# DLRM tower: Gram matrices in plain fp32, dense features folded into the pairs tensors, and a loop pipelined one block deep across PE, ACT and DVE

A Trainium2 kernel in raw Bass, reviewed for correctness before it was run.

## The reference

~~~python
import numpy as np
import jax
import jax.numpy as jnp
def _softmax(x, axis=-1):
    return jax.nn.softmax(x, axis=axis)
def _gelu(x):
    return jax.nn.gelu(x, approximate=True)
def _silu(x):
    return jax.nn.silu(x)
def _sigmoid(x):
    return jax.nn.sigmoid(x)
def _layernorm(x, axis=-1, eps=1e-05):
    m = jnp.mean(x, axis=axis, keepdims=True)
    v = jnp.var(x, axis=axis, keepdims=True)
    return (x - m) / jnp.sqrt(v + eps)
def _scatter_add(tgt, idx, src, axis=0):
    return tgt.at[idx].add(src)
def _segment_sum(src, seg, n):
    return jax.ops.segment_sum(src, seg, n)
kernel_name = 'mk_dlrm_tower_d1_rec_r8_55c258'
def setup_inputs(seed: int=0):
    np.random.seed(seed)
    _w = jnp.asarray
    def _rec_inputs():
        import jax
        import jax.numpy as jnp
        _tk = jax.random.key(seed)
        ids = jnp.stack([jax.random.randint(jax.random.fold_in(_tk, 200 + f), (2048,), 0, v, jnp.int32) for f, v in enumerate([12500, 1250, 1000, 12500, 1250, 1250, 1000, 125000, 1000, 1000, 12500, 1000, 1250, 1000, 12500, 1000, 1250, 1000, 12500, 1000, 1000, 12500, 12500, 12500, 1250, 1250])], axis=1)
        tbl_0 = 0.05 * jax.random.normal(jax.random.fold_in(_tk, 500 + 0), (12500, 128), jnp.float32)
        tbl_1 = 0.05 * jax.random.normal(jax.random.fold_in(_tk, 500 + 1), (1250, 128), jnp.float32)
        tbl_2 = 0.05 * jax.random.normal(jax.random.fold_in(_tk, 500 + 2), (1000, 128), jnp.float32)
        tbl_3 = 0.05 * jax.random.normal(jax.random.fold_in(_tk, 500 + 3), (12500, 128), jnp.float32)
        tbl_4 = 0.05 * jax.random.normal(jax.random.fold_in(_tk, 500 + 4), (1250, 128), jnp.float32)
        tbl_5 = 0.05 * jax.random.normal(jax.random.fold_in(_tk, 500 + 5), (1250, 128), jnp.float32)
        tbl_6 = 0.05 * jax.random.normal(jax.random.fold_in(_tk, 500 + 6), (1000, 128), jnp.float32)
        tbl_7 = 0.05 * jax.random.normal(jax.random.fold_in(_tk, 500 + 7), (125000, 128), jnp.float32)
        tbl_8 = 0.05 * jax.random.normal(jax.random.fold_in(_tk, 500 + 8), (1000, 128), jnp.float32)
        tbl_9 = 0.05 * jax.random.normal(jax.random.fold_in(_tk, 500 + 9), (1000, 128), jnp.float32)
        tbl_10 = 0.05 * jax.random.normal(jax.random.fold_in(_tk, 500 + 10), (12500, 128), jnp.float32)
        tbl_11 = 0.05 * jax.random.normal(jax.random.fold_in(_tk, 500 + 11), (1000, 128), jnp.float32)
        tbl_12 = 0.05 * jax.random.normal(jax.random.fold_in(_tk, 500 + 12), (1250, 128), jnp.float32)
        tbl_13 = 0.05 * jax.random.normal(jax.random.fold_in(_tk, 500 + 13), (1000, 128), jnp.float32)
        tbl_14 = 0.05 * jax.random.normal(jax.random.fold_in(_tk, 500 + 14), (12500, 128), jnp.float32)
        tbl_15 = 0.05 * jax.random.normal(jax.random.fold_in(_tk, 500 + 15), (1000, 128), jnp.float32)
        tbl_16 = 0.05 * jax.random.normal(jax.random.fold_in(_tk, 500 + 16), (1250, 128), jnp.float32)
        tbl_17 = 0.05 * jax.random.normal(jax.random.fold_in(_tk, 500 + 17), (1000, 128), jnp.float32)
        tbl_18 = 0.05 * jax.random.normal(jax.random.fold_in(_tk, 500 + 18), (12500, 128), jnp.float32)
        tbl_19 = 0.05 * jax.random.normal(jax.random.fold_in(_tk, 500 + 19), (1000, 128), jnp.float32)
        tbl_20 = 0.05 * jax.random.normal(jax.random.fold_in(_tk, 500 + 20), (1000, 128), jnp.float32)
        tbl_21 = 0.05 * jax.random.normal(jax.random.fold_in(_tk, 500 + 21), (12500, 128), jnp.float32)
        tbl_22 = 0.05 * jax.random.normal(jax.random.fold_in(_tk, 500 + 22), (12500, 128), jnp.float32)
        tbl_23 = 0.05 * jax.random.normal(jax.random.fold_in(_tk, 500 + 23), (12500, 128), jnp.float32)
        tbl_24 = 0.05 * jax.random.normal(jax.random.fold_in(_tk, 500 + 24), (1250, 128), jnp.float32)
        tbl_25 = 0.05 * jax.random.normal(jax.random.fold_in(_tk, 500 + 25), (1250, 128), jnp.float32)
        _rk = jax.random.fold_in(_tk, 7)
        r_dense_features = -0.000520686 + 1.00062 * jax.random.normal(jax.random.fold_in(_rk, 101), (2048, 128), jnp.float32)
        W_top1 = 0.0405887 * jax.random.normal(jax.random.fold_in(_tk, 801), (607, 512), jnp.float32)
        W_top2 = 0.0441942 * jax.random.normal(jax.random.fold_in(_tk, 802), (512, 256), jnp.float32)
        W_top3 = 0.0625 * jax.random.normal(jax.random.fold_in(_tk, 803), (256, 1), jnp.float32)
        b_top1 = jnp.zeros((512,), jnp.float32)
        b_top2 = jnp.zeros((256,), jnp.float32)
        return (r_dense_features, ids, tbl_0, tbl_1, tbl_2, tbl_3, tbl_4, tbl_5, tbl_6, tbl_7, tbl_8, tbl_9, tbl_10, tbl_11, tbl_12, tbl_13, tbl_14, tbl_15, tbl_16, tbl_17, tbl_18, tbl_19, tbl_20, tbl_21, tbl_22, tbl_23, tbl_24, tbl_25, W_top1, b_top1, W_top2, b_top2, W_top3)
    r_dense_features, ids, tbl_0, tbl_1, tbl_2, tbl_3, tbl_4, tbl_5, tbl_6, tbl_7, tbl_8, tbl_9, tbl_10, tbl_11, tbl_12, tbl_13, tbl_14, tbl_15, tbl_16, tbl_17, tbl_18, tbl_19, tbl_20, tbl_21, tbl_22, tbl_23, tbl_24, tbl_25, W_top1, b_top1, W_top2, b_top2, W_top3 = _rec_inputs()
    def _L0_rec_setup():
        import jax, jax.numpy as jnp
        import numpy as np
        NUM_SPARSE = 26
        EMBED_DIM = 128
        BATCH = 2048
        key = jax.random.key(seed)
        k1, k2 = jax.random.split(key)
        dense_features = jax.random.normal(k1, (BATCH, EMBED_DIM), dtype=jnp.float32)
        sparse_features = jax.random.normal(k2, (BATCH, NUM_SPARSE, EMBED_DIM), dtype=jnp.float32)
        return {'dense_features': dense_features, 'sparse_features': sparse_features}
    _L0_rec_all = _L0_rec_setup()
    _L0_rec_in = {k: v for k, v in _L0_rec_all.items() if k in ()}
    del _L0_rec_all
    return {'r_dense_features': r_dense_features, 'ids': ids, 'tbl_0': tbl_0, 'tbl_1': tbl_1, 'tbl_2': tbl_2, 'tbl_3': tbl_3, 'tbl_4': tbl_4, 'tbl_5': tbl_5, 'tbl_6': tbl_6, 'tbl_7': tbl_7, 'tbl_8': tbl_8, 'tbl_9': tbl_9, 'tbl_10': tbl_10, 'tbl_11': tbl_11, 'tbl_12': tbl_12, 'tbl_13': tbl_13, 'tbl_14': tbl_14, 'tbl_15': tbl_15, 'tbl_16': tbl_16, 'tbl_17': tbl_17, 'tbl_18': tbl_18, 'tbl_19': tbl_19, 'tbl_20': tbl_20, 'tbl_21': tbl_21, 'tbl_22': tbl_22, 'tbl_23': tbl_23, 'tbl_24': tbl_24, 'tbl_25': tbl_25, 'W_top1': W_top1, 'b_top1': b_top1, 'W_top2': W_top2, 'b_top2': b_top2, 'W_top3': W_top3}
def reference(r_dense_features, ids, tbl_0, tbl_1, tbl_2, tbl_3, tbl_4, tbl_5, tbl_6, tbl_7, tbl_8, tbl_9, tbl_10, tbl_11, tbl_12, tbl_13, tbl_14, tbl_15, tbl_16, tbl_17, tbl_18, tbl_19, tbl_20, tbl_21, tbl_22, tbl_23, tbl_24, tbl_25, W_top1, b_top1, W_top2, b_top2, W_top3):
    import jax
    import jax.numpy as jnp
    def _L0_rec_ref(dense_features, sparse_features):
        import jax, jax.numpy as jnp
        import numpy as np
        NUM_SPARSE = 26
        EMBED_DIM = 128
        BATCH = 2048
        F = NUM_SPARSE + 1
        combined = jnp.concatenate([dense_features[:, None, :], sparse_features], axis=1)
        interactions = jnp.einsum('bfd,bgd->bfg', combined, combined)
        iu, ju = jnp.triu_indices(F, k=1)
        interactions_flat = interactions[:, iu, ju]
        return jnp.concatenate([dense_features, interactions_flat], axis=1)
    e = jnp.stack([tbl_0[ids[:, 0]], tbl_1[ids[:, 1]], tbl_2[ids[:, 2]], tbl_3[ids[:, 3]], tbl_4[ids[:, 4]], tbl_5[ids[:, 5]], tbl_6[ids[:, 6]], tbl_7[ids[:, 7]], tbl_8[ids[:, 8]], tbl_9[ids[:, 9]], tbl_10[ids[:, 10]], tbl_11[ids[:, 11]], tbl_12[ids[:, 12]], tbl_13[ids[:, 13]], tbl_14[ids[:, 14]], tbl_15[ids[:, 15]], tbl_16[ids[:, 16]], tbl_17[ids[:, 17]], tbl_18[ids[:, 18]], tbl_19[ids[:, 19]], tbl_20[ids[:, 20]], tbl_21[ids[:, 21]], tbl_22[ids[:, 22]], tbl_23[ids[:, 23]], tbl_24[ids[:, 24]], tbl_25[ids[:, 25]]], axis=1)
    z = _L0_rec_ref(r_dense_features, e)
    z = z.reshape(z.shape[0], -1)
    h = jnp.concatenate([z, r_dense_features], axis=1)
    h = jnp.maximum(h @ W_top1 + b_top1, 0.0)
    h = jnp.maximum(h @ W_top2 + b_top2, 0.0)
    y = h @ W_top3
    return y
_drawn_inputs = setup_inputs
def setup_inputs(seed=0):
    import zlib
    import numpy as np
    out = dict(_drawn_inputs(seed))
    spreads = {'b_top1': (0.0, 0.1), 'b_top2': (0.0, 0.1)}
    factors = {}
    for name, (base, spread) in spreads.items():
        noise = np.random.default_rng([zlib.crc32(name.encode()), seed]).standard_normal(out[name].shape)
        drawn = base * np.exp(spread * noise) if base else spread * noise
        out[name] = jnp.asarray(drawn.astype(out[name].dtype))
    for name, factor in factors.items():
        out[name] = (out[name] * factor).astype(out[name].dtype)
    return out
~~~

## The kernel before

This version passed the check below.

~~~python
import concourse.bass as bass
from concourse import mybir
from contextlib import ExitStack
F32 = mybir.dt.float32
F32R = mybir.dt.float32r
I32 = mybir.dt.int32
ALU = mybir.AluOpType
ACT = mybir.ActivationFunctionType
P = 128
TABLES = 26
FEATS = TABLES + 1
SLOTS = 28
WIDE = 32
TILES = 16
BLOCKS = TILES // 2
QUAD = 4
QUADS = SLOTS // QUAD
GROUP = 4
BATCH = 4
BATCHES = P // (GROUP * BATCH)
COLS = SLOTS // GROUP
HALF = P // GROUP
H1, H2 = 512, 256
K1, K2 = H1 // P, H2 // P
N = 2 * P
def dlrm(nc, x, ids, tables, w_dense, w_pairs, b1, w2, b2, w3, y):
    x_v = x.rearrange("(p t) d -> p t d", t=TILES)
    ids_v = ids.rearrange("(p t) f -> p t f", t=TILES)
    ctx = ExitStack()
    with ctx:
        def sb(name, shape, dt=F32):
            return ctx.enter_context(nc.sbuf_tensor(name, shape, dt))
        def pb(name, shape):
            return ctx.enter_context(nc.psum_tensor(name, shape, F32))
        def sem(name):
            return ctx.enter_context(nc.semaphore(name))
        idx = [sb(f"idx{i}", [P, TABLES], I32) for i in range(2)]
        rows = [sb(f"rows{i}", [P, FEATS, P]) for i in range(2)]
        et_hi = [sb(f"et_hi{i}", [P, P, WIDE], F32R) for i in range(2)]
        et_lo = [sb(f"et_lo{i}", [P, P, WIDE], F32R) for i in range(2)]
        xt_hi = sb("xt_hi", [P, GROUP, 2, HALF], F32R)
        xt_lo = sb("xt_lo", [P, GROUP, 2, HALF], F32R)
        gram = sb("gram", [P, SLOTS, 2 * HALF])
        pairs = sb("pairs", [P, GROUP, COLS, 2 * HALF])
        pairs_hi = sb("pairs_hi", [P, GROUP, COLS, 2 * HALF], F32R)
        pairs_lo = sb("pairs_lo", [P, GROUP, COLS, 2 * HALF], F32R)
        h1 = sb("h1", [P, K1, N])
        h2 = sb("h2", [P, K2, 2, P])
        y_sb = sb("y_sb", [P, TILES])
        w1 = sb("w1", [P, COLS + 2, H1])
        w1_hi = sb("w1_hi", [P, COLS + 1, H1], F32R)
        w1_lo = sb("w1_lo", [P, COLS + 1, H1], F32R)
        w2_sb = sb("w2_sb", [P, K1, H2])
        w3_sb = sb("w3_sb", [P, K2])
        b1_sb = sb("b1_sb", [P, K1])
        b2_sb = sb("b2_sb", [P, K2])
        ident = sb("ident", [P, P])
        ps_t = [pb(f"ps_t{i}", [P, QUAD, P]) for i in range(2)]
        ps_g = [pb(f"ps_g{i}", [P, BATCH * GROUP * SLOTS + 64]) for i in range(2)]
        ps_1 = pb("ps_1", [P, K1, N])
        ps_2 = pb("ps_2", [P, K2, N])
        ps_y = pb("ps_y", [P, 512])
        weights_in = sem("weights_in")
        ident_ready = sem("ident_ready")
        zeros_ready = sem("zeros_ready")
        w1_steps = sem("w1_steps")
        idx_in = [sem(f"idx_in{i}") for i in range(2)]
        x_in = [sem(f"x_in{i}") for i in range(2)]
        gathered = [[sem(f"gathered{i}_{q}") for q in range(QUADS)] for i in range(2)]
        transposed = sem("transposed")
        hi_ready = sem("hi_ready")
        lo_ready = sem("lo_ready")
        gram_ready = sem("gram_ready")
        gram_dve = sem("gram_dve")
        gram_act = sem("gram_act")
        pairs_in = [sem(f"pairs_in{i}") for i in range(GROUP)]
        pairs_hi_ready = sem("pairs_hi_ready")
        pairs_lo_ready = sem("pairs_lo_ready")
        layer1 = sem("layer1")
        h1_ready = sem("h1_ready")
        layer2 = sem("layer2")
        h2_ready = sem("h2_ready")
        layer3 = sem("layer3")
        y_ready = sem("y_ready")
        y_out = sem("y_out")
        def quad(q):
            return range(QUAD * q, min(QUAD * q + QUAD, FEATS))
        def quad_slots(t, q):
            return t[:, :, QUAD * q:QUAD * q + len(quad(q))].rearrange("p b f -> p f b")
        def stationary(t, g):
            return t[:, GROUP * g:GROUP * (g + 1), :].rearrange("p b f -> p (b f)")
        def moving(t, g):
            return t[:, GROUP * g:GROUP * (g + 1), 0:SLOTS]
        def strip_out(par, m, i):
            s0 = HALF * par + BATCH * m
            return gram[32 * i:32 * i + 32, :, s0:s0 + BATCH].rearrange("p g s -> p s g")
        def strip_in(m, i):
            a = ps_g[m % 2][32 * i:32 * i + 32, 0:BATCH * GROUP * SLOTS]
            return a.rearrange("p (s c g) -> p s c g", s=BATCH, c=GROUP)[:, :, i, :]
        block = ctx.enter_context(nc.Block())
        @block.sync
        def _(sp):
            def load_tile(par, tile):
                sp.dma_start(idx[par][:, :], ids_v[:, bass.ds(tile, 1), :].rearrange("p t f -> p (t f)")).then_inc(idx_in[par], 16)
                sp.dma_start(rows[par][:, 0, :], x_v[:, bass.ds(tile, 1), :].rearrange("p t d -> p (t d)")).then_inc(x_in[par], 16)
            def move_pairs(n):
                for i in range(GROUP):
                    sp.wait_ge(gram_dve if i < 2 else gram_act, 2 * BATCHES * (n + 1))
                    for j in range(GROUP):
                        sp.dma_start(pairs[32 * j:32 * j + 32, i, :, :],
                                     gram[32 * i:32 * i + 32, COLS * j:COLS * (j + 1), :]).then_inc(pairs_in[i], 16)
            load_tile(0, 0)
            load_tile(1, 1)
            sp.dma_start(w1[:, 0:COLS, :], w_pairs).then_inc(weights_in, 16)
            sp.dma_start(w1[:, COLS:COLS + 2, :], w_dense).then_inc(weights_in, 16)
            sp.dma_start(w2_sb[:, :, :], w2.rearrange("(k p) n -> p k n", p=P)).then_inc(weights_in, 16)
            sp.dma_start(b1_sb[:, :], b1).then_inc(weights_in, 16)
            sp.dma_start(b2_sb[:, :], b2).then_inc(weights_in, 16)
            sp.dma_start(w3_sb[:, :], w3).then_inc(weights_in, 16)
            with sp.Fori(0, BLOCKS - 1) as n:
                for par in range(2):
                    sp.wait_ge(transposed, 2 * QUADS * n + QUADS * (par + 1))
                    load_tile(par, 2 * n + 2 + par)
                move_pairs(n)
            move_pairs(BLOCKS - 1)
            sp.wait_ge(y_ready, BLOCKS + 1)
            sp.dma_start(y.rearrange("(p t) o -> p (t o)", t=TILES), y_sb[:, :]).then_inc(y_out, 16)
            sp.wait_ge(y_out, 16)
        @block.gpsimd
        def _(pool):
            pool.memset(ident[:, :], 0.0).then_inc(ident_ready, 1)
            pool.wait_ge(ident_ready, 1)
            pool.affine_select(out=ident[:, :], in_=ident[:, :], compare_op=ALU.not_equal, fill=1.0,
                               base=0, pattern=[[-1, P]], channel_multiplier=1).then_inc(ident_ready, 1)
            def gather_tile(par, uses, freed):
                pool.wait_ge(idx_in[par], 16 * uses)
                pool.nop(nofuse=True)
                for q in range(QUADS):
                    if freed is not None:
                        pool.wait_ge(transposed, freed + q + 1)
                        pool.nop(nofuse=True)
                    for f in quad(q):
                        if f:
                            pool.indirect_dma_start(
                                rows[par][:, f, :], None, tables[f - 1],
                                bass.IndirectOffsetOnAxis(idx[par][:, f - 1:f], 0)).then_inc(gathered[par][q], 16)
            for par in range(2):
                gather_tile(par, 1, None)
            with pool.Fori(0, BLOCKS - 1) as m:
                for par in range(2):
                    gather_tile(par, m + 2, 2 * QUADS * m + QUADS * par)
        @block.tensor
        def _(pe):
            pe.wait_ge(ident_ready, 2)
            pe.wait_ge(zeros_ready, 4)
            pe.wait_ge(w1_steps, 3)
            pe.wait_ge(weights_in, 6 * 16)
            with pe.Fori(0, BLOCKS) as n:
                for par in range(2):
                    for q in range(QUADS):
                        done = QUADS * par + q
                        if q == 0:
                            pe.wait_ge(x_in[par], 16 * (n + 1))
                        pe.wait_ge(gathered[par][q], 16 * (len(quad(q)) - (q == 0)) * (n + 1))
                        if done >= 2:
                            pe.wait_ge(lo_ready, 2 * QUADS * n + done - 1)
                        for f in quad(q):
                            last = nc.tensor.transpose(ps_t[done % 2][:, f % QUAD, :], rows[par][:, f, :], ident[:, :])
                        last.then_inc(transposed, 1)
                    pe.wait_ge(lo_ready, 2 * QUADS * n + QUADS * (par + 1))
                    for m in range(BATCHES):
                        done = BATCHES * par + m
                        if done >= 2:
                            pe.wait_ge(gram_dve, 2 * BATCHES * n + done - 1)
                            pe.wait_ge(gram_act, 2 * BATCHES * n + done - 1)
                        for s in range(BATCH):
                            g = BATCH * m + s
                            out = ps_g[done % 2][:, GROUP * SLOTS * s:GROUP * SLOTS * (s + 1)]
                            nc.tensor.matmul(out, stationary(et_hi[par], g), moving(et_hi[par], g), start=True, stop=False)
                            nc.tensor.matmul(out, stationary(et_hi[par], g), moving(et_lo[par], g), start=False, stop=False)
                            last = nc.tensor.matmul(out, stationary(et_lo[par], g), moving(et_hi[par], g), start=False, stop=True)
                        last.then_inc(gram_ready, 1)
                pe.wait_ge(pairs_lo_ready, GROUP * (n + 1))
                for h in range(K1):
                    hc = slice(P * h, P * h + P)
                    for k in range(COLS + 1):
                        if k < COLS:
                            hi, lo = pairs_hi[:, :, k, :], pairs_lo[:, :, k, :]
                        else:
                            hi = xt_hi[:, :, :, :].rearrange("p i t s -> p (i t s)")
                            lo = xt_lo[:, :, :, :].rearrange("p i t s -> p (i t s)")
                        nc.tensor.matmul(ps_1[:, h, :], w1_hi[:, k, hc], hi, start=(k == 0), stop=False)
                        nc.tensor.matmul(ps_1[:, h, :], w1_hi[:, k, hc], lo, start=False, stop=False)
                        last = nc.tensor.matmul(ps_1[:, h, :], w1_lo[:, k, hc], hi, start=False, stop=(k == COLS))
                    if h % 2:
                        last.then_inc(layer1, 1)
                pe.wait_ge(h1_ready, K1 * (n + 1))
                for h in range(K2):
                    for k in range(K1):
                        last = nc.tensor.matmul(ps_2[:, h, :], w2_sb[:, k, P * h:P * h + P], h1[:, k, :],
                                                start=(k == 0), stop=(k == K1 - 1))
                last.then_inc(layer2, 1)
                pe.wait_ge(h2_ready, K2 * (n + 1))
                pe.wait_ge(y_ready, n + 1)
                for t in range(2):
                    for k in range(K2):
                        last = nc.tensor.matmul(ps_y[:, t:t + 1], h2[:, k, t, :], w3_sb[:, k:k + 1], start=(k == 0), stop=(k == K2 - 1))
                last.then_inc(layer3, 1)
        @block.scalar
        def _(act):
            act.wait_ge(w1_steps, 1)
            nc.scalar.copy(w1_hi[:, :, :], w1[:, 0:COLS + 1, :]).then_inc(w1_steps, 1)
            with act.Fori(0, BLOCKS) as n:
                for par in range(2):
                    for q in range(QUADS):
                        act.wait_ge(transposed, 2 * QUADS * n + QUADS * par + q + 1)
                        bank = ps_t[(QUADS * par + q) % 2]
                        if q == 0:
                            nc.scalar.copy(xt_hi[:, :, par, :], bank[:, 0, :].rearrange("p (s i) -> p i s", i=GROUP))
                        nc.scalar.copy(quad_slots(et_hi[par], q), bank[:, 0:len(quad(q)), :]).then_inc(hi_ready, 1)
                    for m in range(BATCHES):
                        act.wait_ge(gram_ready, 2 * BATCHES * n + BATCHES * par + m + 1)
                        nc.scalar.copy(strip_out(par, m, 2), strip_in(m, 2))
                        nc.scalar.copy(strip_out(par, m, 3), strip_in(m, 3)).then_inc(gram_act, 1)
                for i in range(GROUP):
                    act.wait_ge(pairs_in[i], 16 * GROUP * (n + 1))
                    nc.scalar.copy(pairs_hi[:, i, :, :], pairs[:, i, :, :]).then_inc(pairs_hi_ready, 1)
                for h in range(K1):
                    if h % 2 == 0:
                        act.wait_ge(layer1, K1 // 2 * n + h // 2 + 1)
                    nc.scalar.activation(h1[:, h, :], ps_1[:, h, :], ACT.Relu, bias=b1_sb[:, h:h + 1]).then_inc(h1_ready, 1)
        @block.vector
        def _(dve):
            for t in (et_hi, et_lo):
                for par in range(2):
                    nc.vector.memset(t[par][:, :, :].bitcast(F32), 0.0).then_inc(zeros_ready, 1)
            nc.vector.memset(y_sb[:, :], 0.0).then_inc(y_ready, 1)
            dve.wait_ge(weights_in, 6 * 16)
            nc.vector.tensor_tensor(w1[:, COLS, :], w1[:, COLS, :], w1[:, COLS + 1, :], ALU.add).then_inc(w1_steps, 1)
            dve.wait_ge(w1_steps, 2)
            nc.vector.tensor_tensor(w1_lo[:, :, :], w1[:, 0:COLS + 1, :], w1_hi[:, :, :].bitcast(F32), ALU.subtract).then_inc(w1_steps, 1)
            with dve.Fori(0, BLOCKS) as n:
                for par in range(2):
                    for q in range(QUADS):
                        dve.wait_ge(hi_ready, 2 * QUADS * n + QUADS * par + q + 1)
                        bank = ps_t[(QUADS * par + q) % 2]
                        if q == 0:
                            nc.vector.tensor_tensor(xt_lo[:, :, par, :], bank[:, 0, :].rearrange("p (s i) -> p i s", i=GROUP),
                                                    xt_hi[:, :, par, :].bitcast(F32), ALU.subtract)
                        nc.vector.tensor_tensor(quad_slots(et_lo[par], q), bank[:, 0:len(quad(q)), :],
                                                quad_slots(et_hi[par], q).bitcast(F32), ALU.subtract).then_inc(lo_ready, 1)
                    for m in range(BATCHES):
                        dve.wait_ge(gram_ready, 2 * BATCHES * n + BATCHES * par + m + 1)
                        nc.vector.tensor_copy(strip_out(par, m, 0), strip_in(m, 0))
                        nc.vector.tensor_copy(strip_out(par, m, 1), strip_in(m, 1)).then_inc(gram_dve, 1)
                for i in range(GROUP):
                    dve.wait_ge(pairs_hi_ready, GROUP * n + i + 1)
                    nc.vector.tensor_tensor(pairs_lo[:, i, :, :], pairs[:, i, :, :], pairs_hi[:, i, :, :].bitcast(F32),
                                            ALU.subtract).then_inc(pairs_lo_ready, 1)
                dve.wait_ge(layer2, n + 1)
                for h in range(K2):
                    nc.vector.tensor_scalar(h2[:, h, :, :].rearrange("p t (s i) -> p i t s", i=GROUP), ps_2[:, h, :].rearrange("p (i t s) -> p i t s", i=GROUP, t=2), b2_sb[:, h:h + 1], 0.0, ALU.add, ALU.max).then_inc(h2_ready, 1)
                dve.wait_ge(layer3, n + 1)
                nc.vector.tensor_copy(y_sb[:, bass.ds(2 * n, 2)], ps_y[:, 0:2]).then_inc(y_ready, 1)
def kernel(**inputs):
    import numpy as np
    import concourse.bacc as bacc
    from concourse.bass_utils import run_bass_kernel_spmd
    nc = bacc.Bacc("TRN2", target_bir_lowering=False, num_devices=1)
    w_top1 = np.asarray(inputs["W_top1"])
    f, g = np.triu_indices(FEATS, k=1)
    w_pairs = np.zeros((P, COLS, H1), w_top1.dtype)
    w_pairs[32 * (g // COLS) + f, g % COLS] = w_top1[P:P + len(f)]
    arrays = {
        "x": inputs["r_dense_features"], "ids": inputs["ids"], "w_pairs": w_pairs,
        "w_dense": np.stack([w_top1[0:P], w_top1[P + len(f):]], axis=1),
        "b1": np.asarray(inputs["b_top1"]).reshape(K1, P).T, "w2": inputs["W_top2"],
        "b2": np.asarray(inputs["b_top2"]).reshape(K2, P).T,
        "w3": np.asarray(inputs["W_top3"]).reshape(K2, P).T,
    }
    arrays.update({f"tbl_{i}": inputs[f"tbl_{i}"] for i in range(TABLES)})
    arrays = {k: np.ascontiguousarray(v) for k, v in arrays.items()}
    ap = {k: nc.dram_tensor(k, v.shape, mybir.dt.from_np(v.dtype), kind="ExternalInput").ap() for k, v in arrays.items()}
    y = nc.dram_tensor("y", (TILES * P, 1), F32, kind="ExternalOutput").ap()
    dlrm(nc, ap["x"], ap["ids"], [ap[f"tbl_{i}"] for i in range(TABLES)], ap["w_dense"], ap["w_pairs"],
         ap["b1"], ap["w2"], ap["b2"], ap["w3"], y)
    return run_bass_kernel_spmd(nc, [arrays], core_ids=[0]).results[0]["y"]
~~~

## The change

The change drops the hi/lo split of the transposed embeddings and forms each Gram matrix with one fp32 matmul, so ACT and DVE can share the PSUM evacuation by even and odd quads. The dense features become column `COLS` of `pairs`, which lets the existing rounding and remainder passes produce their hi and lo parts. The first block's transposes and Grams are peeled off, and each later trip runs the MLP of block n-1 among the transposes and Grams of block n, so that PE has work while pairs are moved and rounded.

~~~diff
--- before.py
+++ after.py
@@ -14,8 +14,9 @@
 TILES = 16
 BLOCKS = TILES // 2
 QUAD = 4
 QUADS = SLOTS // QUAD
+EVEN, ODD = (QUADS + 1) // 2, QUADS // 2
 GROUP = 4
 BATCH = 4
 BATCHES = P // (GROUP * BATCH)
 COLS = SLOTS // GROUP
@@ -35,16 +36,13 @@
         def sem(name):
             return ctx.enter_context(nc.semaphore(name))
         idx = [sb(f"idx{i}", [P, TABLES], I32) for i in range(2)]
         rows = [sb(f"rows{i}", [P, FEATS, P]) for i in range(2)]
-        et_hi = [sb(f"et_hi{i}", [P, P, WIDE], F32R) for i in range(2)]
-        et_lo = [sb(f"et_lo{i}", [P, P, WIDE], F32R) for i in range(2)]
-        xt_hi = sb("xt_hi", [P, GROUP, 2, HALF], F32R)
-        xt_lo = sb("xt_lo", [P, GROUP, 2, HALF], F32R)
+        et = [sb(f"et{i}", [P, P, WIDE]) for i in range(2)]
         gram = sb("gram", [P, SLOTS, 2 * HALF])
-        pairs = sb("pairs", [P, GROUP, COLS, 2 * HALF])
-        pairs_hi = sb("pairs_hi", [P, GROUP, COLS, 2 * HALF], F32R)
-        pairs_lo = sb("pairs_lo", [P, GROUP, COLS, 2 * HALF], F32R)
+        pairs = sb("pairs", [P, GROUP, COLS + 1, 2 * HALF])
+        pairs_hi = sb("pairs_hi", [P, GROUP, COLS + 1, 2 * HALF], F32R)
+        pairs_lo = sb("pairs_lo", [P, GROUP, COLS + 1, 2 * HALF], F32R)
         h1 = sb("h1", [P, K1, N])
         h2 = sb("h2", [P, K2, 2, P])
         y_sb = sb("y_sb", [P, TILES])
         w1 = sb("w1", [P, COLS + 2, H1])
@@ -67,10 +65,10 @@
         idx_in = [sem(f"idx_in{i}") for i in range(2)]
         x_in = [sem(f"x_in{i}") for i in range(2)]
         gathered = [[sem(f"gathered{i}_{q}") for q in range(QUADS)] for i in range(2)]
         transposed = sem("transposed")
-        hi_ready = sem("hi_ready")
-        lo_ready = sem("lo_ready")
+        et_act = sem("et_act")
+        et_dve = sem("et_dve")
         gram_ready = sem("gram_ready")
         gram_dve = sem("gram_dve")
         gram_act = sem("gram_act")
         pairs_in = [sem(f"pairs_in{i}") for i in range(GROUP)]
@@ -90,8 +88,10 @@
         def stationary(t, g):
             return t[:, GROUP * g:GROUP * (g + 1), :].rearrange("p b f -> p (b f)")
         def moving(t, g):
             return t[:, GROUP * g:GROUP * (g + 1), 0:SLOTS]
+        def dense_slot(par):
+            return pairs[:, :, COLS, HALF * par:HALF * (par + 1)]
         def strip_out(par, m, i):
             s0 = HALF * par + BATCH * m
             return gram[32 * i:32 * i + 32, :, s0:s0 + BATCH].rearrange("p g s -> p s g")
         def strip_in(m, i):
@@ -106,9 +106,9 @@
             def move_pairs(n):
                 for i in range(GROUP):
                     sp.wait_ge(gram_dve if i < 2 else gram_act, 2 * BATCHES * (n + 1))
                     for j in range(GROUP):
-                        sp.dma_start(pairs[32 * j:32 * j + 32, i, :, :],
+                        sp.dma_start(pairs[32 * j:32 * j + 32, i, 0:COLS, :],
                                      gram[32 * i:32 * i + 32, COLS * j:COLS * (j + 1), :]).then_inc(pairs_in[i], 16)
             load_tile(0, 0)
             load_tile(1, 1)
             sp.dma_start(w1[:, 0:COLS, :], w_pairs).then_inc(weights_in, 16)
@@ -150,51 +150,47 @@
                 for par in range(2):
                     gather_tile(par, m + 2, 2 * QUADS * m + QUADS * par)
         @block.tensor
         def _(pe):
-            pe.wait_ge(ident_ready, 2)
-            pe.wait_ge(zeros_ready, 4)
-            pe.wait_ge(w1_steps, 3)
-            pe.wait_ge(weights_in, 6 * 16)
-            with pe.Fori(0, BLOCKS) as n:
-                for par in range(2):
-                    for q in range(QUADS):
-                        done = QUADS * par + q
-                        if q == 0:
-                            pe.wait_ge(x_in[par], 16 * (n + 1))
-                        pe.wait_ge(gathered[par][q], 16 * (len(quad(q)) - (q == 0)) * (n + 1))
-                        if done >= 2:
-                            pe.wait_ge(lo_ready, 2 * QUADS * n + done - 1)
-                        for f in quad(q):
-                            last = nc.tensor.transpose(ps_t[done % 2][:, f % QUAD, :], rows[par][:, f, :], ident[:, :])
-                        last.then_inc(transposed, 1)
-                    pe.wait_ge(lo_ready, 2 * QUADS * n + QUADS * (par + 1))
-                    for m in range(BATCHES):
-                        done = BATCHES * par + m
-                        if done >= 2:
-                            pe.wait_ge(gram_dve, 2 * BATCHES * n + done - 1)
-                            pe.wait_ge(gram_act, 2 * BATCHES * n + done - 1)
-                        for s in range(BATCH):
-                            g = BATCH * m + s
-                            out = ps_g[done % 2][:, GROUP * SLOTS * s:GROUP * SLOTS * (s + 1)]
-                            nc.tensor.matmul(out, stationary(et_hi[par], g), moving(et_hi[par], g), start=True, stop=False)
-                            nc.tensor.matmul(out, stationary(et_hi[par], g), moving(et_lo[par], g), start=False, stop=False)
-                            last = nc.tensor.matmul(out, stationary(et_lo[par], g), moving(et_hi[par], g), start=False, stop=True)
-                        last.then_inc(gram_ready, 1)
+            def transpose_tile(n, par):
+                for q in range(QUADS):
+                    if q == 0:
+                        pe.wait_ge(x_in[par], 16 * (n + 1))
+                    pe.wait_ge(gathered[par][q], 16 * (len(quad(q)) - (q == 0)) * (n + 1))
+                    if q >= 2 and q % 2 == 0:
+                        pe.wait_ge(et_act, EVEN * (2 * n + par) + q // 2)
+                    elif q >= 2:
+                        pe.wait_ge(et_dve, ODD * (2 * n + par) + q // 2)
+                    for f in quad(q):
+                        last = nc.tensor.transpose(ps_t[q % 2][:, f % QUAD, :], rows[par][:, f, :], ident[:, :])
+                    last.then_inc(transposed, 1)
+            def gram_tile(n, par):
+                pe.wait_ge(et_act, EVEN * (2 * n + par + 1))
+                pe.wait_ge(et_dve, ODD * (2 * n + par + 1))
+                for m in range(BATCHES):
+                    if m >= 2:
+                        pe.wait_ge(gram_dve, BATCHES * (2 * n + par) + m - 1)
+                        pe.wait_ge(gram_act, BATCHES * (2 * n + par) + m - 1)
+                    elif par == 1:
+                        pe.wait_ge(gram_dve, BATCHES * (2 * n + par) + m - 1)
+                        pe.wait_ge(gram_act, BATCHES * (2 * n + par) + m - 1)
+                    for s in range(BATCH):
+                        g = BATCH * m + s
+                        out = ps_g[m % 2][:, GROUP * SLOTS * s:GROUP * SLOTS * (s + 1)]
+                        last = nc.tensor.matmul(out, stationary(et[par], g), moving(et[par], g), start=True, stop=True)
+                    last.then_inc(gram_ready, 1)
+            def mlp_1(n):
                 pe.wait_ge(pairs_lo_ready, GROUP * (n + 1))
                 for h in range(K1):
                     hc = slice(P * h, P * h + P)
                     for k in range(COLS + 1):
-                        if k < COLS:
-                            hi, lo = pairs_hi[:, :, k, :], pairs_lo[:, :, k, :]
-                        else:
-                            hi = xt_hi[:, :, :, :].rearrange("p i t s -> p (i t s)")
-                            lo = xt_lo[:, :, :, :].rearrange("p i t s -> p (i t s)")
+                        hi, lo = pairs_hi[:, :, k, :], pairs_lo[:, :, k, :]
                         nc.tensor.matmul(ps_1[:, h, :], w1_hi[:, k, hc], hi, start=(k == 0), stop=False)
                         nc.tensor.matmul(ps_1[:, h, :], w1_hi[:, k, hc], lo, start=False, stop=False)
                         last = nc.tensor.matmul(ps_1[:, h, :], w1_lo[:, k, hc], hi, start=False, stop=(k == COLS))
                     if h % 2:
                         last.then_inc(layer1, 1)
+            def mlp_2_3(n):
                 pe.wait_ge(h1_ready, K1 * (n + 1))
                 for h in range(K2):
                     for k in range(K1):
                         last = nc.tensor.matmul(ps_2[:, h, :], w2_sb[:, k, P * h:P * h + P], h1[:, k, :],
@@ -205,64 +201,104 @@
                 for t in range(2):
                     for k in range(K2):
                         last = nc.tensor.matmul(ps_y[:, t:t + 1], h2[:, k, t, :], w3_sb[:, k:k + 1], start=(k == 0), stop=(k == K2 - 1))
                 last.then_inc(layer3, 1)
+            pe.wait_ge(ident_ready, 2)
+            transpose_tile(0, 0)
+            pe.wait_ge(zeros_ready, 2)
+            gram_tile(0, 0)
+            transpose_tile(0, 1)
+            gram_tile(0, 1)
+            pe.wait_ge(w1_steps, 3)
+            pe.wait_ge(weights_in, 6 * 16)
+            with pe.Fori(1, BLOCKS) as n:
+                transpose_tile(n, 0)
+                mlp_1(n - 1)
+                gram_tile(n, 0)
+                transpose_tile(n, 1)
+                mlp_2_3(n - 1)
+                gram_tile(n, 1)
+            mlp_1(BLOCKS - 1)
+            mlp_2_3(BLOCKS - 1)
         @block.scalar
         def _(act):
-            act.wait_ge(w1_steps, 1)
-            nc.scalar.copy(w1_hi[:, :, :], w1[:, 0:COLS + 1, :]).then_inc(w1_steps, 1)
-            with act.Fori(0, BLOCKS) as n:
-                for par in range(2):
-                    for q in range(QUADS):
-                        act.wait_ge(transposed, 2 * QUADS * n + QUADS * par + q + 1)
-                        bank = ps_t[(QUADS * par + q) % 2]
-                        if q == 0:
-                            nc.scalar.copy(xt_hi[:, :, par, :], bank[:, 0, :].rearrange("p (s i) -> p i s", i=GROUP))
-                        nc.scalar.copy(quad_slots(et_hi[par], q), bank[:, 0:len(quad(q)), :]).then_inc(hi_ready, 1)
-                    for m in range(BATCHES):
-                        act.wait_ge(gram_ready, 2 * BATCHES * n + BATCHES * par + m + 1)
-                        nc.scalar.copy(strip_out(par, m, 2), strip_in(m, 2))
-                        nc.scalar.copy(strip_out(par, m, 3), strip_in(m, 3)).then_inc(gram_act, 1)
+            def et_tile(n, par):
+                for q in range(0, QUADS, 2):
+                    act.wait_ge(transposed, QUADS * (2 * n + par) + q + 1)
+                    if q == 0:
+                        nc.scalar.copy(dense_slot(par), ps_t[0][:, 0, :].rearrange("p (s i) -> p i s", i=GROUP))
+                    nc.scalar.copy(quad_slots(et[par], q), ps_t[0][:, 0:len(quad(q)), :]).then_inc(et_act, 1)
+            def gram_tile(n, par):
+                for m in range(BATCHES):
+                    act.wait_ge(gram_ready, BATCHES * (2 * n + par) + m + 1)
+                    nc.scalar.copy(strip_out(par, m, 2), strip_in(m, 2))
+                    nc.scalar.copy(strip_out(par, m, 3), strip_in(m, 3)).then_inc(gram_act, 1)
+            def round_pairs(n):
                 for i in range(GROUP):
                     act.wait_ge(pairs_in[i], 16 * GROUP * (n + 1))
                     nc.scalar.copy(pairs_hi[:, i, :, :], pairs[:, i, :, :]).then_inc(pairs_hi_ready, 1)
+            def relu_1(n):
                 for h in range(K1):
                     if h % 2 == 0:
                         act.wait_ge(layer1, K1 // 2 * n + h // 2 + 1)
                     nc.scalar.activation(h1[:, h, :], ps_1[:, h, :], ACT.Relu, bias=b1_sb[:, h:h + 1]).then_inc(h1_ready, 1)
+            act.wait_ge(w1_steps, 1)
+            nc.scalar.copy(w1_hi[:, :, :], w1[:, 0:COLS + 1, :]).then_inc(w1_steps, 1)
+            for par in range(2):
+                et_tile(0, par)
+                gram_tile(0, par)
+            with act.Fori(1, BLOCKS) as n:
+                round_pairs(n - 1)
+                et_tile(n, 0)
+                relu_1(n - 1)
+                gram_tile(n, 0)
+                et_tile(n, 1)
+                gram_tile(n, 1)
+            round_pairs(BLOCKS - 1)
+            relu_1(BLOCKS - 1)
         @block.vector
         def _(dve):
-            for t in (et_hi, et_lo):
-                for par in range(2):
-                    nc.vector.memset(t[par][:, :, :].bitcast(F32), 0.0).then_inc(zeros_ready, 1)
+            def et_tile(n, par):
+                for q in range(1, QUADS, 2):
+                    dve.wait_ge(transposed, QUADS * (2 * n + par) + q + 1)
+                    nc.vector.tensor_copy(quad_slots(et[par], q), ps_t[1][:, 0:len(quad(q)), :]).then_inc(et_dve, 1)
+            def gram_tile(n, par):
+                for m in range(BATCHES):
+                    dve.wait_ge(gram_ready, BATCHES * (2 * n + par) + m + 1)
+                    nc.vector.tensor_copy(strip_out(par, m, 0), strip_in(m, 0))
+                    nc.vector.tensor_copy(strip_out(par, m, 1), strip_in(m, 1)).then_inc(gram_dve, 1)
+            def rest_of_pairs(n):
+                for i in range(GROUP):
+                    dve.wait_ge(pairs_hi_ready, GROUP * n + i + 1)
+                    nc.vector.tensor_tensor(pairs_lo[:, i, :, :], pairs[:, i, :, :], pairs_hi[:, i, :, :].bitcast(F32),
+                                            ALU.subtract).then_inc(pairs_lo_ready, 1)
+            def relu_2(n):
+                dve.wait_ge(layer2, n + 1)
+                for h in range(K2):
+                    nc.vector.tensor_scalar(h2[:, h, :, :].rearrange("p t (s i) -> p i t s", i=GROUP),
+                                            ps_2[:, h, :].rearrange("p (i t s) -> p i t s", i=GROUP, t=2),
+                                            b2_sb[:, h:h + 1], 0.0, ALU.add, ALU.max).then_inc(h2_ready, 1)
+                dve.wait_ge(layer3, n + 1)
+                nc.vector.tensor_copy(y_sb[:, bass.ds(2 * n, 2)], ps_y[:, 0:2]).then_inc(y_ready, 1)
+            for par in range(2):
+                nc.vector.memset(et[par][:, :, FEATS:WIDE], 0.0).then_inc(zeros_ready, 1)
             nc.vector.memset(y_sb[:, :], 0.0).then_inc(y_ready, 1)
             dve.wait_ge(weights_in, 6 * 16)
             nc.vector.tensor_tensor(w1[:, COLS, :], w1[:, COLS, :], w1[:, COLS + 1, :], ALU.add).then_inc(w1_steps, 1)
             dve.wait_ge(w1_steps, 2)
             nc.vector.tensor_tensor(w1_lo[:, :, :], w1[:, 0:COLS + 1, :], w1_hi[:, :, :].bitcast(F32), ALU.subtract).then_inc(w1_steps, 1)
-            with dve.Fori(0, BLOCKS) as n:
-                for par in range(2):
-                    for q in range(QUADS):
-                        dve.wait_ge(hi_ready, 2 * QUADS * n + QUADS * par + q + 1)
-                        bank = ps_t[(QUADS * par + q) % 2]
-                        if q == 0:
-                            nc.vector.tensor_tensor(xt_lo[:, :, par, :], bank[:, 0, :].rearrange("p (s i) -> p i s", i=GROUP),
-                                                    xt_hi[:, :, par, :].bitcast(F32), ALU.subtract)
-                        nc.vector.tensor_tensor(quad_slots(et_lo[par], q), bank[:, 0:len(quad(q)), :],
-                                                quad_slots(et_hi[par], q).bitcast(F32), ALU.subtract).then_inc(lo_ready, 1)
-                    for m in range(BATCHES):
-                        dve.wait_ge(gram_ready, 2 * BATCHES * n + BATCHES * par + m + 1)
-                        nc.vector.tensor_copy(strip_out(par, m, 0), strip_in(m, 0))
-                        nc.vector.tensor_copy(strip_out(par, m, 1), strip_in(m, 1)).then_inc(gram_dve, 1)
-                for i in range(GROUP):
-                    dve.wait_ge(pairs_hi_ready, GROUP * n + i + 1)
-                    nc.vector.tensor_tensor(pairs_lo[:, i, :, :], pairs[:, i, :, :], pairs_hi[:, i, :, :].bitcast(F32),
-                                            ALU.subtract).then_inc(pairs_lo_ready, 1)
-                dve.wait_ge(layer2, n + 1)
-                for h in range(K2):
-                    nc.vector.tensor_scalar(h2[:, h, :, :].rearrange("p t (s i) -> p i t s", i=GROUP), ps_2[:, h, :].rearrange("p (i t s) -> p i t s", i=GROUP, t=2), b2_sb[:, h:h + 1], 0.0, ALU.add, ALU.max).then_inc(h2_ready, 1)
-                dve.wait_ge(layer3, n + 1)
-                nc.vector.tensor_copy(y_sb[:, bass.ds(2 * n, 2)], ps_y[:, 0:2]).then_inc(y_ready, 1)
+            for par in range(2):
+                et_tile(0, par)
+                gram_tile(0, par)
+            with dve.Fori(1, BLOCKS) as n:
+                rest_of_pairs(n - 1)
+                et_tile(n, 0)
+                gram_tile(n, 0)
+                et_tile(n, 1)
+                relu_2(n - 1)
+                gram_tile(n, 1)
+            rest_of_pairs(BLOCKS - 1)
+            relu_2(BLOCKS - 1)
 def kernel(**inputs):
     import numpy as np
     import concourse.bacc as bacc
     from concourse.bass_utils import run_bass_kernel_spmd
~~~

## The check

The check is the build for the chip, then a run in the instruction-level simulator with its race detector on. The run must end, and the outputs must be finite and agree with the reference within bounds. The ways it can end:

A. it passes
B. a data race: two accesses to the same memory (SBUF, PSUM or DRAM) that nothing orders, a PSUM bank conflict among them
C. a semaphore race: a wait that different increments can meet, or an increment or clear that is not ordered with a wait and can change what the wait sees
D. deadlock or hang: instructions wait on each other for ever, whether the build finds the cycle, the simulator stops, or the run times out
E. NaN or inf turns up in an output or on the way
F. wrong values: finite, but they differ from the reference by more than the check allows
G. a read of memory that was never written or still holds another tile's data, or an access out of bounds
H. the build refuses the kernel: no space, an operand or instruction that the hardware rules do not allow, or a check of the builder such as low-precision accumulation
I. the chip stops the program with an error

## The review, before the run

**Space.** `ps_t` takes 2 banks, `ps_g` 2, `ps_1` 2, `ps_2` 1 and `ps_y` 1, which is all 8. SBUF shrinks, since four 16 KiB split tensors become two. Nothing here should stop the build. The fp32 matmul on `et` uses the shapes the fp32r one used.

**`ps_t`.** Bank 0 is read only by ACT (q = 0, 2, 4, 6) and bank 1 only by DVE (q = 1, 3, 5). With T = 2n+par, q=2 waits for `et_act` 4T+1, q=3 for `et_dve` 3T+1, and q=6 for `et_act` 4T+3. Each is exactly the previous user of that bank. For q = 0 and 1, the preceding `gram_tile` waited for all 4 and 3 evacuations. Safe.

**`ps_g`.** For m >= 2 the wait is 8T+m-1. For par 1 and m = 0, 1 it is 8T-1 and 8T. For par 0 there is no wait, but `mlp_1(n - 1)` stands before it. Its `pairs_lo_ready` wait implies that both engines finished `gram_tile(n-1, 1)`. Safe. ACT and DVE read different quadrants of the bank.

**`et`.** The memset covers slots 27..31 and the quads fill 0..26, so nothing is read unwritten. PE waits for `zeros_ready` 2. Rewriting `et[par]` follows a later `transposed`, which PE issues after the Gram that read it. Safe.

**`ps_1`, `h1`, `ps_2`, `h2`, `ps_y`.** `layer1` rises 2 per block, `h1_ready` 4, `h2_ready` 2, and `y_ready` ends at 9 as SP expects. Each rewrite lies behind a wait on its reader. Safe.

**`gram`.** `gram_tile(n, 0)` follows `round_pairs(n-1)` on ACT and `rest_of_pairs(n-1)` on DVE. Both stand behind `pairs_in`, so the DMAs have finished reading. Safe.

**Deadlock.** The orders on PE, ACT and DVE agree in every trip. `transpose_tile(n, 0)` needs ACT past `round_pairs(n-1)` and DVE past `rest_of_pairs(n-1)`. Those need only SP's moves and the Grams of block n-1. No cycle.

**Weights.** PE waits for `w1_steps` and `weights_in` before its loop. ACT's use of `b1_sb` is covered through `w1_steps` 1, which DVE raises after `weights_in`.

**`pairs`, columns 0..6.** `move_pairs(n)` waits for `gram_dve` at 16(n+1). DVE reaches that after `rest_of_pairs(n-1)`, so these columns are not overwritten early.

**`pairs`, column `COLS`: the least trusted place.** The dense column is no longer a separate tensor. ACT writes it in `et_tile` with `nc.scalar.copy(dense_slot(par), ...)`. It is read by ACT in `round_pairs` and by DVE in `rest_of_pairs`, whose subtract takes `pairs[:, i, :, :]`, now including column 7.

In trip n ACT runs `round_pairs(n - 1)` and then `et_tile(n, 0)`. Its only wait before the write is `transposed >= 14n+1`. PE gives that from the first quad of `transpose_tile(n, 0)`, which comes before `mlp_1(n - 1)` and so before any wait on `pairs_lo_ready`. That transpose depends only on `x_in`, `gathered` and the Grams of block n-1.

Meanwhile DVE is released by `pairs_hi_ready` and reads `pairs[:, i, 7, 0:64]`. Nothing makes ACT wait for `pairs_lo_ready`.

With n=1, `pairs_hi_ready` reaches 4 as ACT finishes i=3. DVE may then start its fourth subtract, while ACT, if `transposed` is already 15, overwrites `pairs[:, 0:4, 7, 0:32]` with block 1's features. The Trainium skill's architecture overview says engines run independently unless a semaphore separates them, and none does here. If the write won, `pairs_lo` would mix two blocks and the values would be wrong too.

`dense_slot(1)` is safe. ACT passes `gram_tile(n, 0)` first, and PE produces that after `mlp_1(n-1)` has waited for `pairs_lo_ready`. Only par 0 is exposed. The old code kept `xt_hi` and `xt_lo` apart and ran PE's layer 1 before the next block's transposes.

**Numerics.** Fp32 Grams are no worse than the three-term split.

Chances: A 7%, B 87%, C 1%, D 1%, E 0.5%, F 2%, G 0.5%, H 1%, I 0%.

Forecast: B.

## The result

The version failed with a data race.

~~~text
RaceCondition: Single-core race (core 0)
WRITE(pairs) without proper synchronization with prior op READ(pairs) which is DVE instruction #44, but this WRITE is only synchronized with DVE instructions through #43.
Prior Instruction I-1535 : DVE TensorTensor wait:S[pairs_hi_ready]>=R[DVE_tmp_1532] out=[dt.float32r@pairs_lo_set:[[2048, 128], [1, 512]]] in=[dt.float32@pairs_set:[[2048, 128], [1, 512]], dt.float32@pairs_hi_set:[[2048, 128], [1, 512]]] op=AluOpType.subtract  update:S[pairs_lo_ready]++1
Current Instruction I-1305 : ACT TensorCopy wait:S[transposed]>=R[Activation_tmp_1302] out=[dt.float32@pairs_set+448:[[2048, 128], [512, 4], [1, 32]]] in=[dt.float32@ps_t0_set:[[512, 128], [1, 4], [4, 32]]] 
~~~

## The repair

A later version passed the same check. Against the failing version:

~~~diff
--- before.py
+++ after.py
@@ -221,10 +221,12 @@
             mlp_2_3(BLOCKS - 1)
         @block.scalar
         def _(act):
-            def et_tile(n, par):
+            def et_tile(n, par, first=False):
                 for q in range(0, QUADS, 2):
                     act.wait_ge(transposed, QUADS * (2 * n + par) + q + 1)
                     if q == 0:
+                        if not first:
+                            act.wait_ge(pairs_lo_ready, GROUP * n)
                         nc.scalar.copy(dense_slot(par), ps_t[0][:, 0, :].rearrange("p (s i) -> p i s", i=GROUP))
                     nc.scalar.copy(quad_slots(et[par], q), ps_t[0][:, 0:len(quad(q)), :]).then_inc(et_act, 1)
             def gram_tile(n, par):
@@ -244,7 +246,7 @@
             act.wait_ge(w1_steps, 1)
             nc.scalar.copy(w1_hi[:, :, :], w1[:, 0:COLS + 1, :]).then_inc(w1_steps, 1)
             for par in range(2):
-                et_tile(0, par)
+                et_tile(0, par, first=True)
                 gram_tile(0, par)
             with act.Fori(1, BLOCKS) as n:
                 round_pairs(n - 1)
~~~

## Which parts matter

Each of these was run through the same check:

- only the part of the repair at lines 224 to 224 (from `def et_tile(n, par):`) of the failing version: failed with a data race, as before
- the repair without its part at lines 228 to 228 (from `nc.scalar.copy(dense_slot(par), ps_t[0][:, 0, :].rearrange("p (s i) ->`) of the failing version: failed with a data race, as before
- the repair without its part at lines 247 to 247 (from `et_tile(0, par)`) of the failing version: passed the check

## Why

The fault is that the new dense column of `pairs` has a second reader on another engine, and nothing makes its next writer wait for that reader.

ACT fills column `COLS` with `nc.scalar.copy(dense_slot(par), ...)`. DVE reads the same column in `rest_of_pairs`, because the subtract takes `pairs[:, i, :, :]`, which is now eight columns wide. In a loop trip ACT runs `round_pairs(n - 1)` and then `et_tile(n, 0)`, while DVE runs `rest_of_pairs(n - 1)`.

The tool's operands fit exactly. The write goes to `pairs_set+448` with `[512, 4], [1, 32]`. Offset 448 is 7 × 64, column 7, and 32 elements in each of four groups is the par 0 half. The read is 512 elements at offset 0, the subtract for i = 0.

The instruction count gives the trip. Before its loop DVE issues three memsets, two `tensor_tensor` and, for each of two tiles, 3 copies in `et_tile` and 16 in `gram_tile`. That makes 5 + 38 = 43. Number 44 is therefore the first subtract of trip n = 1, reading block 0.

ACT's knowledge of DVE stops at #43. `round_pairs(0)` waits for `pairs_in`, and SP issues the first of those DMAs only after `gram_dve` reaches 16, which #43 raises. ACT's last wait before the write is `transposed` ≥ 14n+1, or 15. PE raises it in `transpose_tile(n, 0)`, before `mlp_1(n - 1)` and so before PE waits for `pairs_lo_ready` 4n. `pairs_hi_ready` runs from ACT to DVE, so it releases the read but does not order the later write after it. All four subtracts are unordered with the write; the tool stopped at the first.

In the version before, the dense parts were in `xt_hi` and `xt_lo`, and PE issued a block's layer 1 before the next block's transposes. ACT also ran that block's relu, behind `layer1`, before the next block's evacuation.

The repair's working line is `act.wait_ge(pairs_lo_ready, GROUP * n)` before the dense copy. DVE raises `pairs_lo_ready` once per subtract, so 4n means that every subtract through block n-1 is done. This is a cure: the missing edge now exists. It adds no cycle, since DVE needs only `pairs_hi_ready`, which ACT has already raised in `round_pairs(n - 1)`.

The runs agree. The signature change alone still races, and so does the repair without the wait. Without the change at the `et_tile(0, par)` call the check passes, because the wait for n = 0 asks for zero. The `first` flag therefore only skips an empty wait.

For par 1 the new wait looks redundant: ACT has by then passed `gram_tile(n, 0)`, which PE produces after its own `pairs_lo_ready` wait. A wait restricted to par 0 should suffice (not run). The runs do not show whether the values would in fact have come out wrong.

## On a chip

It could do harm on a chip: if ACT's copy lands before the subtract for group i has read column 7, the par 0 half of that column of `pairs_lo` in group i becomes the next block's dense features minus the previous block's `pairs_hi`, and layer 1 of the previous block is silently wrong for those samples. This rests on the code and on the Trainium skill's architecture overview, which says that engines run in parallel and only semaphores order them. No chip run is shown, and the late subtracts, i = 3 above all, are the likeliest to be overtaken.

## The review in hindsight

The review was right, in letter, buffer and pair of engines. The deciding step was to list the readers of the dense column after the merge and then ask what ACT waits for before rewriting it: "Nothing makes ACT wait for `pairs_lo_ready`." It backed this by tracing `transposed` to a point on PE ahead of `mlp_1(n - 1)`, and it gave the right trip and value, n=1 and 15.

It also cleared `dense_slot(1)` with an actual chain of waits, which separates the exposed half from the covered one.

One small narrowing: its example speaks of the fourth subtract, the one likeliest to overlap in time. The tool reported the first, i = 0. The write spans all four groups and is unordered with every one of the four reads, so the set of unordered pairs was larger than the example suggested.

## What to carry to other kernels

When a separate buffer is folded into a larger one, list its readers again: a whole-tensor operation on another engine may now read the folded part, and the next write must wait for that engine's completion count. A semaphore that releases the reader does not protect it from the next write; look for one that the reader raises and the writer waits on, directly or through a chain. Do this again when a loop is pipelined, because moving a producer ahead of a consumer can remove a chain that used to give the order.
